# A change to a kernel

A Trainium2 kernel in raw Bass. Each change is traced through the code before it is run; then its result is given, and at the end why.

## The inputs

The reference program's inputs, by name, type and shape:

~~~text
x: float32 [1250, 768]
src: int32 [41250]
dst: int32 [41250]
L0_gnn_W1: float32 [1024, 768]
L0_gnn_att_src1: float32 [8, 128]
L0_gnn_att_dst1: float32 [8, 128]
L0_gnn_b1: float32 [1024]
L0_gnn_W2: float32 [768, 1024]
L0_gnn_att_src2: float32 [1, 768]
L0_gnn_att_dst2: float32 [1, 768]
L0_gnn_b2: float32 [768]
L0_ffn_phi: float32 [4, 1024, 768]
L0_ffn_w1: float32 [4, 768, 384]
L0_ffn_b1: float32 [4, 384]
L0_ffn_w2: float32 [4, 384, 768]
L0_ffn_b2: float32 [4, 768]
~~~

## The kernel

This version passes the check below. Parts that the changes do not touch are left out, as marked.

~~~python
import itertools
import math
import numpy as np
import concourse.bass as bass
from concourse import mybir
F32 = mybir.dt.float32
F16 = mybir.dt.float16
I32 = mybir.dt.int32
ALU = mybir.AluOpType
ACT = mybir.ActivationFunctionType
AX_X = mybir.AxisListType.X
ds = bass.ds
P = 128
N = 1250
NT = -(-N // P)
NP = NT * P
# ... lines 17 to 19 left out
ET = EB * BLOCK
# ... lines 21 to 25 left out
EXPERTS = 4
SLOTS = 1024
HID = 384
KH = HID // P
ST = EXPERTS * SLOTS // P
STE = SLOTS // P
HALF = N // 2
BANK = 512
CHUNKS = ((0, 512), (512, 512), (1024, N - 1024))
GROUP = 36
EDGES = GROUP * P
# ... lines 37 to 39 left out
HALF_PADDED = 628
CHUNKS_HALF = ((0, 512), (512, HALF - 512))
# ... lines 42 to 58 left out
S_PROB = 4096.0
S_COMB = 1.0
# ... lines 61 to 64 left out
def split_product(eng, out, lhs, rhs, first, last):
    (lh, ll), (rh, rl) = lhs, rhs
    eng.matmul(out, lh, rh, start=first, stop=False, skip_group_check=True)
    eng.matmul(out, lh, rl, start=False, stop=False, skip_group_check=True)
    return eng.matmul(out, ll, rh, start=False, stop=last, skip_group_check=True)
def rolled(eng, step, first, loop_from, loop_to, end):
    assert (loop_to - loop_from) % 2 == 0
    for k in range(first, loop_from):
# ... lines 73 to 78 left out
class Memory:
    def __init__(self, nc):
        self.nc, self.at = nc, -(-nc.sbuf_base // 64) * 64
        self.end, self.n = nc.sbuf_usable_end, 0
    def __call__(self, name, shape, dtype):
        size = int(np.prod(shape[1:])) * (2 if dtype == F16 else 4)
        assert self.at + size <= self.end, (name, self.at + size - self.end)
        self.n += 1
        got = self.nc.alloc_sbuf_tensor_at(f"{name}_{self.n}", list(shape), dtype, offset=self.at)
        self.at += -(-size // 64) * 64
        return got
def build(nc, x, edges, w1t, att1, gb1, w2t, att2, gb2, phi, fw1, fb1, fw2, fb2, out):
    mem = Memory(nc)
    taken = []
    def sem(name):
        taken.append(nc.alloc_semaphore(name=name))
        return taken[-1]
# ... lines 96 to 100 left out
    const = constants(nc, mem, sem)
# ... lines 102 to 109 left out
    v2 = [mem(f"v2_{q}", [P, KC, 2], F16) for q in ("hi", "lo")]
    base = mem.at
    xw_both = mem("xw", [P, NT, 2, EXPERTS * HID], F16)
    after_xw = mem.at
    mem.at = after_xw - NT * NP * 4
    ln_c = mem("ln_c", [P, NT, NP], F32)
    assert mem.at == after_xw
    mem.at = after_xw - NT * NP * 4
    pt = mem("pt", [P, NT, 2, NT, P], F16)
    assert mem.at == after_xw
    h1 = mem("h1", [P, HEADS, 2, NP], F16)
    after_h1 = mem.at
    mem.at = after_xw + 2 * NP * 2
# ... lines 123 to 128 left out
    early.at = base
    mem.at = temps
    in_s, in_bias = sem("in_s"), sem("in_bias")
    first_stage(nc, mem, early, sem, const, x, edges, w1t, att1, w2t, att2, gb1, h, nad1, scratch["a1"], s_row1,
                in_s, bias_col, in_bias, v2, ln_c)
    assert early.at <= after_xw
    mem.at = temps
    attend_heads(nc, mem, sem, const, ln_c, h, h1, nad1, s_row1, in_s, bias_col, in_bias, scratch["a1"],
                 scratch["inv"])
    new_part()
    mem.at = after_xw
    x2t = [mem(f"x2t_{q}", [P, KD, NP], F16) for q in ("hi", "lo")]
# ... lines 141 to 143 left out
    mem.at = after_h1
    z = [mem(f"z_{q}", [P, NT, D], F16) for q in ("hi", "lo")]
    in_phi = [sem(f"in_phi{i}") for i in range(2)]
    ph_hi, ph_lo = sem("ph_hi"), sem("ph_lo")
    phf, ph, after_phi = second_layer(nc, mem, sem, const, ln_c, pt, h1t, z, v2, x2t, xw, w2t, fw1, gb2, x,
                                      scratch["a2"], scratch["x1"], phi, in_phi, ph_hi, ph_lo)
    mem.at = temps
    running_max = mem("running_max", [P, NP], F32)
    end_running = mem.at
    hid = [mem(f"hid_{q}", [P, ST, HID], F16) for q in ("hi", "lo")]
# ... lines 154 to 156 left out
    dispatch(nc, mem, sem, const, x2t, xw, phi, fb1, running_max, hid, scratch["logits"], slots_top,
             scratch["row_max"], phf, ph, after_phi, in_phi, ph_hi, ph_lo)
    mem.at = base
    comb = [mem(f"comb_{q}", [P, EXPERTS * KH, NP], F16) for q in ("hi", "lo")]
    end_comb = mem.at
    assert end_comb <= temps
    mem.at = after_top
    slot_sums = mem("slot_sums", [EXPERTS * STRIPS, NP], F32)
    after_sums = mem.at
    mem.at = end_comb
    logits_in = mem("logits_in", [P, STE // 2, 2, HALF], F32)
    wf2 = [mem(f"wf2_{k}", [P, D], F32) for k in range((end_running - mem.at) // (D * 4))]
    assert mem.at <= end_running
    mem.at = after_sums
# ... lines 171 to 174 left out
    mem.at = end_running
    wt2 = [mem(f"wt2_{q}", [P, EXPERTS * KH, D], F16) for q in ("hi", "lo")]
    assert mem.at <= end_hid
    mem.at = after_sums
    expert_outputs(nc, mem, sem, comb, slot_sums, wf2, wt2, in_w2, fb2, scratch["x1"], out)
    assert mem.at <= late_at
def constants(nc, mem, sem):
    ident = mem("ident", [P, P], F32)
    picks = mem("picks", [P, EXPERTS, EXPERTS], F32)
    one = mem("one", [P, 1], F32)
    eps = mem("eps", [P, 1], F32)
    none = mem("none", [P, 1], F32)
    iota = mem("iota", [P, NP], F16)
    zeros = mem("zeros", [P, BANK], F16)
    filled, made = sem("const_filled"), sem("const_made")
    with nc.Block() as block:
        @block.gpsimd
        def _(eng):
            eng.memset(ident[:, :], 0.0).then_inc(filled, 1)
            eng.memset(picks[:, :, :], 0.0).then_inc(filled, 1)
            eng.memset(one[:, :], 1.0).then_inc(made, 1)
            eng.memset(eps[:, :], 1e-5).then_inc(made, 1)
            eng.memset(none[:, :], NONE).then_inc(made, 1)
            eng.memset(zeros[:, :], 0.0).then_inc(made, 1)
            eng.iota(iota[:, :], [[1, NP]], base=0, channel_multiplier=0,
                     allow_small_or_imprecise_dtypes=True).then_inc(made, 1)
            eng.wait_ge(filled, 2)
            eng.affine_select(out=ident[:, :], in_=ident[:, :], compare_op=ALU.not_equal, fill=1.0,
                              base=0, pattern=[[-1, P]], channel_multiplier=1).then_inc(made, 1)
            eng.affine_select(out=picks[:, :, :], in_=picks[:, :, :], compare_op=ALU.not_equal,
                              fill=1.0, base=0, pattern=[[1, EXPERTS], [-1, EXPERTS]],
                              channel_multiplier=0).then_inc(made, 1)
            eng.wait_ge(made, 7)
    return {"ident": ident, "picks": picks, "one": one, "eps": eps, "none": none, "iota": iota, "zeros": zeros}
def first_stage(nc, mem, early, sem, const, rows, edges, w1t, att1, w2t, att2, bias, h, nad, a_rows, s_row, in_s,
                bias_col, in_bias, v2, ln_c):
    XS, XT, RING, PIECE = 4, 3, 3, 6
# ... lines 212 to 218 stand in the diff
    w1f = early("w1f", [P, KD, C1], F32)
    normed = early("normed", [P, 2, D], F32)
    att = early("att", [P, 2, C1], F32)
    early_end = early.at
    early.at = early_at
    attb = early("attb", [P, 2, D], F32)
    w2f = early("w2f", [P, D], F32)
    early.at = early_end
    wt_at = mem.at
    wt = [mem(f"wt_{q}", [P, KD, C1], F16) for q in ("hi", "lo")]
    after_wt = mem.at
    mem.at = wt_at
    lns = mem("lns", [P, N], F32)
    rounded = mem("rounded", [P, HALF], F32)
    above = mem("above", [P, HALF], F32)
    rest = mem("rest", [P, HALF], F32)
    assert mem.at <= after_wt - PIECE * HALF_PADDED * 2 // 32 * 32
    mem.at = after_wt - PIECE * HALF_PADDED * 2 // 32 * 32
    one_src = mem("one_src", [P, RING * PIECE, HALF_PADDED], F16)
    after_rows = mem.at
    upper = mem("upper", [P, ET], F32)
    mem.at = after_rows
    number = mem("number", [P, 3, N], F32)
    after_one = mem.at
    mem.at = after_wt
    within = mem("within", [P, NT, ET], F16)
    ranks = mem("ranks", [P, NT, ET], F16)
    assert mem.at <= after_one
    mem.at = after_one
    weighted = mem("weighted", [P, 2, C1], F32)
    unread = mem("unread", [P, 2, D], F16)
    stats = mem("stats", [P, NT, 2, 6], F32)
    mv = mem("mv", [P, NT, 2], F32)
    dev, inv, rstd = (mem(n, [P, NT], F32) for n in ("dev", "inv", "rstd"))
    a_all = mem("a_all", [P, NT, 2 * HEADS], F32)
    a_src = mem("a_src", [P, HEADS, NT], F32)
    a_turned = mem("a_turned", [HEADS * NT, P], F32)
    v2f = mem("v2f", [P, KC, 2], F32)
    raw = mem("raw", [P, 2, ET], I32)
# ... lines 258 to 273 stand in the diff
    minus_level = mem("minus_level", [P, P], F16)
    in_x, in_w1, in_att, in_attb, in_w2f = (
        [sem(f"fs_in_x{i}") for i in range(XS)], [sem(f"fs_in_w1_{i}") for i in range(KD)], sem("fs_in_att"),
        sem("fs_in_attb"), sem("fs_in_w2"))
    stats_ready, mean_ready, dev_ready, rstd_ready, normed_ready = (
        sem("fs_stats"), sem("fs_mean"), sem("fs_dev"), sem("fs_rstd"), sem("fs_normed"))
    x_turned, x_hi, x_lo = sem("fs_xt"), sem("fs_x_hi"), sem("fs_x_lo")
    wt_hi, wt_lo = sem("fs_wt_hi"), sem("fs_wt_lo")
    h_done, h_read, weighted_ready, a_done, a_read = (
        sem("fs_h"), sem("fs_h_read"), sem("fs_weighted"), sem("fs_a"), sem("fs_a_read"))
    a_turn, a_kept, stored = sem("fs_a_turn"), sem("fs_a_kept"), sem("fs_stored")
    v2_ready, v2_hi, v2_lo = sem("fs_v2"), sem("fs_v2_hi"), sem("fs_v2_lo")
    in_edges, iotas, pads, casts, prep = (
        sem("fs_in_edges"), sem("fs_iotas"), sem("fs_pads"), sem("fs_casts"), sem("fs_prep"))
    ends_turned, top_ready, top_turned = sem("fs_ends_t"), sem("fs_top"), sem("fs_top_t")
    row_ready, bounds_ready, levels = (
# ... lines 290 to 295 stand in the diff
        sem("fs_cleared"), sem("fs_number"), sem("fs_ln_pads"), sem("fs_ln"), sem("fs_out"))
    un = 1.0 / (S_NORM * S_WEIGHT)
    with nc.psum_tensor("fs", [P, 8, BANK], F32) as banks, nc.Block() as block:
        x_out = banks[:, 0:2, :].rearrange("p b n -> p (b n)")
        small = banks[:, 2, :]
        a_out = banks[:, 7, :]
        def h_out(t):
            return banks[:, 3 + 2 * (t % 2):5 + 2 * (t % 2), :].rearrange("p b n -> p (b n)")
        def counts(g):
            return banks[:, ds(2 * (g % 2), 2), :].rearrange("p b n -> p (b n)")[:, 0:HALF]
        def spans(eng, shifts):
            eng.wait_ge(bounds_ready, 2)
            first = 0
            for j in range(NT):
                last = eng.value_load(bounds[0:1, 0, j:j + 1], min_val=1, max_val=MOST)
                shift = eng.value_load(bounds[0:1, 1, j:j + 1], min_val=-GROUP * MOST, max_val=ET) \
                    if shifts else None
                yield j, first, last, shift
                first = last
        def first_column(g, shift):
            return nc.s_assert_within(GROUP * g + shift, 0, ET - 1, skip_runtime_bounds_check_because=(
                "the bounds are clamped to the columns of edges"))
        def place(b, i):
            return ((b + 1) % RING) * PIECE + i
        def ring(b):
            return (b + 1) % RING
        def tile_of(j, g, first):
            later = (g - first + 127) // 128
            return nc.s_assert_within((j + 2) % 3 + (j % 3 - (j + 2) % 3) * later, 0, 2,
                                      skip_runtime_bounds_check_because="it is one of two places")
        @block.sync
        def _(eng):
# ... lines 328 to 348 left out
            eng.dma_start(bias_col[:, :], bias.rearrange("o (h c) -> (o c) h", h=HEADS),
# ... lines 350 to 366 left out
        def _(eng):
            eng.iota(spread[:, :, :], [[1, P], [0, PIECE]], base=0, channel_multiplier=0,
# ... lines 369 to 371 left out
            eng.iota(up[:, :], [[1, ET]], base=1, channel_multiplier=0,
                     allow_small_or_imprecise_dtypes=True).then_inc(iotas, 1)
            eng.iota(down[:, :], [[-1, ET]], base=ET, channel_multiplier=0,
                     allow_small_or_imprecise_dtypes=True).then_inc(iotas, 1)
            eng.iota(tiles[:, :], [[1, NT]], base=0, channel_multiplier=0,
# ... lines 377 to 380 left out
        def _(eng):
            full = [P, NT, ET]
            def tiles_of_edges():
                eng.memset(src[:, ET:ETP], float(NO_NODE)).then_inc(pads, 1)
                eng.memset(dst[:, ET:ETP], float(NO_NODE)).then_inc(pads, 1)
                eng.memset(worth[:, ET:ETP], 1.0).then_inc(pads, 1)
                eng.wait_ge(in_edges, 16)
                eng.tensor_scalar(dst_tile_i[:, :], raw[:, 1, :], P.bit_length() - 1, None,
                                  ALU.arith_shift_right).then_inc(casts, 1)
                eng.wait_ge(casts, 1)
                eng.tensor_copy(dst_tile[:, :], dst_tile_i[:, :]).then_inc(casts, 1)
                eng.wait_ge(casts, 2)
                eng.wait_ge(iotas, 3)
                eng.tensor_tensor(within[:, :, :], dst_tile[:, :].unsqueeze(1).to_broadcast(full),
                                  tiles[:, :].unsqueeze(2).to_broadcast(full), ALU.is_equal).then_inc(prep, 1)
            def ranks_of_blocks(n, rank):
                eng.wait_ge(prep, 2 * n + 1)
                eng.tensor_tensor(ranks[:, :, :], within[:, :, :],
                                  rank[:, :].unsqueeze(1).to_broadcast(full), ALU.mult).then_inc(prep, 1)
            def farthest_ranks(n):
                eng.wait_ge(prep, 2 * n + 2)
                eng.tensor_reduce(ends[:, n * NT:(n + 1) * NT], ranks[:, :, :], AX_X, ALU.max).then_inc(prep, 1)
            def nodes_of_edges():
                eng.tensor_copy(src[:, 0:ET], raw[:, 0, :]).then_inc(casts, 1)
                eng.tensor_copy(dst[:, 0:ET], raw[:, 1, :]).then_inc(casts, 1)
                eng.wait_ge(casts, 4)
                eng.wait_ge(pads, 3)
                eng.tensor_scalar(upper[:, :], src[:, 0:ET], float(HALF), None, ALU.is_ge).then_inc(casts, 1)
                eng.wait_ge(casts, 5)
                eng.tensor_scalar(worth[:, 0:ET], upper[:, :], RADIX - 1.0, 1.0, ALU.mult, ALU.add)\
# ... lines 411 to 416 stand in the diff
            def bounds_of_tiles():
                r = row
                eng.wait_ge(top_turned, 1)
                eng.tensor_scalar(r[:, 0, :], small[0:1, P + NT:P + 2 * NT], -1.0, float(ET),
                                  ALU.mult, ALU.add).then_inc(row_ready, 1)
                eng.wait_ge(row_ready, 1)
                eng.tensor_scalar(r[:, 0, :], r[:, 0, :], float(ET - 1), None, ALU.min).then_inc(row_ready, 1)
                eng.wait_ge(row_ready, 2)
                eng.tensor_scalar(r[:, 1, :], r[:, 0, :], 1.0, None, ALU.add).then_inc(row_ready, 1)
                eng.wait_ge(row_ready, 3)
                eng.tensor_tensor(r[:, 1, :], r[:, 1, :], small[0:1, P:P + NT], ALU.max).then_inc(row_ready, 1)
                eng.wait_ge(row_ready, 4)
                eng.tensor_tensor(r[:, 7, :], r[:, 1, :], r[:, 0, :], ALU.subtract).then_inc(row_ready, 1)
                eng.wait_ge(row_ready, 5)
                eng.tensor_scalar(r[:, 7, :], r[:, 7, :], 1.0 / GROUP, 0.5 - 0.5 / GROUP, ALU.mult, ALU.add)\
                   .then_inc(row_ready, 1)
                eng.wait_ge(row_ready, 6)
                eng.tensor_scalar(r[:, 7, :], r[:, 7, :], ROUND, None, ALU.add).then_inc(row_ready, 1)
                eng.wait_ge(row_ready, 7)
                eng.tensor_scalar(r[:, 2, :], r[:, 7, :], -ROUND, None, ALU.add).then_inc(row_ready, 1)
# ... lines 437 to 443 left out
                eng.scalar_tensor_tensor(r[:, 6, :], r[:, 5, :], -float(GROUP), r[:, 0, :], ALU.mult, ALU.add)\
# ... lines 445 to 478 left out
                eng.tensor_reduce(a_all[:, t, :], weighted[:, :, :].rearrange("p s (h c) -> p (s h) c", c=P),
                                  AX_X, ALU.add).then_inc(a_done, 1)
            def second_weights(k):
                if k == 0:
                    eng.wait_ge(in_attb, 16)
                eng.wait_ge(in_w2f, 16 * (k + 1))
                for n in range(2):
                    if k:
                        eng.wait_ge(v2_ready, 2 * k + n - 1)
                    eng.tensor_tensor_reduce(unread[:, n, :], w2f[:, :], attb[:, n, :], 1.0, 0.0,
                                             ALU.mult, ALU.add, v2f[:, k, n:n + 1]).then_inc(v2_ready, 1)
            def logits():
                eng.wait_ge(a_done, NT)
                eng.tensor_scalar(a_src[:, :, :], a_all[:, :, 0:HEADS].rearrange("p t h -> p h t"),
                                  un, None, ALU.mult).then_inc(a_read, 1)
                eng.tensor_scalar(nad[:, :].rearrange("p (h t) -> p h t", h=HEADS),
                                  a_all[:, :, HEADS:].rearrange("p t h -> p h t"),
                                  -0.8 * un, None, ALU.mult).then_inc(a_read, 1)
            def rows_of(j, g, at, b):
                eng.wait_ge(free, PIECES * g + b + 1)
# ... lines 499 to 505 stand in the diff
                       .then_inc(src_ready, 1)
            def unpack(g, tile):
                lower, upper_half = number[:, ds(tile, 1), 0:HALF], number[:, ds(tile, 1), HALF:N]
                eng.wait_ge(above_ready, g + 2)
                eng.scalar_tensor_tensor(rest[:, :], above[:, :], -RADIX, counts(g + 2), ALU.mult, ALU.add)\
                   .then_inc(bank_read, 1)
                eng.scalar_tensor_tensor(upper_half, above[:, :].unsqueeze(1), float(EDGES // 2), upper_half,
                                         ALU.add, ALU.add).then_inc(number_ready, 1)
                eng.wait_ge(bank_read, g + 3)
                eng.scalar_tensor_tensor(lower, rest[:, :].unsqueeze(1), float(EDGES // 2), lower,
                                         ALU.add, ALU.add).then_inc(number_ready, 1)
            def finish(j):
                eng.wait_ge(ln_ready, j + 1)
                eng.scalar_tensor_tensor(ln_c[:, j, 0:N], lns[:, :], NONE_TIMES, lns[:, :],
                                         ALU.mult, ALU.min).then_inc(out_ready, 1)
            def clear(tile):
                eng.memset(number[:, tile, :], 0.0).then_inc(cleared, 1)
            def low_w1(k):
                eng.wait_ge(wt_hi, k + 1)
                eng.scalar_tensor_tensor(wt[1][:, k, :], w1f[:, k, :], S_WEIGHT, wt[0][:, k, :],
# ... lines 526 to 564 left out
            eng.wait_ge(casts, 7)
            eng.wait_ge(levels, 3)
            eng.memset(from_tile[:, 0:1], 0.0).then_inc(dst_ready, 1)
            for j, first, last, shift in spans(eng, True):
                with eng.Fori(first, last) as g:
                    at = first_column(g, shift)
                    eng.wait_ge(dst_ready, PIECES * g + 1)
                    eng.tensor_scalar(from_tile[:, :], dst[:, ds(at, GROUP)], -float(j * P), None, ALU.add)\
                       .then_inc(from_ready, 1)
                    eng.wait_ge(from_ready, g + 1)
                    for b in range(PIECES):
                        if b == PIECES // 2:
                            eng.wait_ge(cleared, 3 + max(j - 2, 0))
                            unpack(g - 1, tile_of(j, g, first))
# ... lines 579 to 593 left out
            unpack(last - 1, (NT - 1) % 3)
# ... lines 595 to 601 left out
        def _(eng):
            def deviation(t):
                eng.wait_ge(mean_ready, t + 1)
                eng.activation(dev[:, t:t + 1], mv[:, t, 1:2], ACT.Sqrt, bias=const["eps"][:, 0:1])\
                   .then_inc(dev_ready, 1)
            def high_x(t):
# ... lines 608 to 610 left out
                eng.activation(xt[0][:, t % XT, :, :], x_out[:, 0:D].rearrange("p (k n) -> p k n", k=KD),
                               ACT.Copy).then_inc(x_hi, 1)
            def read_h(t):
                eng.wait_ge(h_done, t + 1)
                eng.activation(h[:, :, t:t + 1, :], h_out(t).rearrange("p (h c) -> p h c", h=HEADS).unsqueeze(2),
                               ACT.Copy, scale=un).then_inc(h_read, 1)
            def round_off(g):
                eng.wait_ge(count_done, g + 2)
                eng.activation(rounded[:, :], counts(g + 2), ACT.Copy, bias=ROUND, scale=1.0 / RADIX)\
                   .then_inc(rounded_ready, 1)
                eng.wait_ge(rounded_ready, g + 2)
                eng.wait_ge(number_ready, 2 * g + 4)
                eng.activation(above[:, :], rounded[:, :], ACT.Copy, bias=-ROUND).then_inc(above_ready, 1)
            def log(j, g):
                eng.wait_ge(number_ready, 2 * g + 4)
                if j >= 1:
                    eng.wait_ge(out_ready, j)
                eng.activation(lns[:, :], number[:, j % 3, :], ACT.Ln, bias=const["none"][:, 0:1], scale=2.0)\
                   .then_inc(ln_ready, 1)
            deviation(0)
            deviation(1)
            for k in range(KD):
                eng.wait_ge(in_w1[k], 16)
                eng.activation(wt[0][:, k, :], w1f[:, k, :], ACT.Copy, scale=S_WEIGHT).then_inc(wt_hi, 1)
                if k == 0:
                    high_x(0)
            deviation(2)
            for t in range(NT):
                if t + 1 < NT:
                    high_x(t + 1)
                if t >= 1:
# ... lines 642 to 650 stand in the diff
                    eng.wait_ge(v2_ready, 2 * KC)
                    eng.activation(v2[0][:, :, :], v2f[:, :, :], ACT.Copy, scale=S_TURN).then_inc(v2_hi, 1)
                if j == 2:
                    eng.wait_ge(a_turn, 1)
                    eng.activation(a_turned[:, :], a_out[0:HEADS * NT, 0:P], ACT.Copy).then_inc(a_kept, 1)
                if j >= 1:
                    log(j - 1, first)
            round_off(last - 1)
            log(NT - 1, last)
        @block.tensor
        def _(eng):
            zeros = const["zeros"]
            def turn_x(t):
                eng.wait_ge(normed_ready, t + 1)
                if t >= 1:
                    eng.wait_ge(x_lo, t)
                for k in range(KD):
                    mm = eng.transpose(x_out[:, k * P:(k + 1) * P], normed[:, t % 2, k * P:(k + 1) * P],
                                       const["ident"][:, :])
                mm.then_inc(x_turned, 1)
# ... lines 671 to 683 left out
            eng.matmul(a_out[:, 0:P], zeros[:, 0:P], zeros[:, 0:P], start=True, stop=True)\
               .then_inc(free, 2)
            turn_x(0)
            turn_x(1)
            for t in range(NT):
# ... lines 689 to 691 left out
                if t == 5:
                    eng.wait_ge(prep, 5)
                    eng.transpose(small[0:2 * NT, 0:P], ends[:, :], const["ident"][:, :]).then_inc(ends_turned, 1)
                if t == 7:
                    eng.wait_ge(top_ready, 1)
                    eng.transpose(small[0:1, P:P + 2 * NT], top[:, :], const["ident"][0:2 * NT, 0:2 * NT])\
                       .then_inc(top_turned, 1)
            eng.wait_ge(weighted_ready, NT - 1)
            eng.wait_ge(h_read, NT - 1)
            eng.wait_ge(levels, 3)
            eng.wait_ge(bounds_ready, 2)
            def open_counts(g, stop):
                for a, n in CHUNKS_HALF:
                    mm = eng.matmul(counts(g)[:, a:a + n], minus_level[:, :], level[:, 0:n],
                                    start=True, stop=stop, skip_group_check=True)
                return mm
            eng.matmul(a_out[:, 0:P], zeros[:, 0:P], zeros[:, 0:P], start=True, stop=True).then_inc(bank_read, 1)
            eng.matmul(a_out[:, 0:P], zeros[:, 0:P], zeros[:, 0:P], start=True, stop=True).then_inc(free, 1)
            open_counts(1, True).then_inc(count_done, 1)
            for j, first, last, _ in spans(eng, False):
                if j == 2:
                    eng.wait_ge(a_read, 1)
                    eng.transpose(a_out[0:HEADS * NT, 0:P], a_src[:, :, :].rearrange("p h t -> p (h t)"),
                                  const["ident"][:, :]).then_inc(a_turn, 1)
                with eng.Fori(first, last) as g:
                    eng.wait_ge(bank_read, g + 1)
# ... lines 718 to 725 stand in the diff
                                mm = eng.matmul(counts(g)[:, a:a + n], one_dst[:, ring(b), :, i],
                                                one_src[:, place(b, i), a:a + n], start=False,
                                                stop=b == PIECES - 1 and i == PIECE - 1, skip_group_check=True)
                        if b < PIECES - 1:
                            mm.then_inc(free, 1)
                    mm.then_inc(count_done, 1)
                    eng.matmul(banks[:, 4, 0:2], zeros[:, 0:P], zeros[:, 0:2], start=True, stop=True)\
                       .then_inc(free, 1)
def attend_heads(nc, mem, sem, const, ln_c, h, h1, nad, s_row, in_s, bias_col, in_bias, a_rows, inv_rows):
    STEPS = HEADS * NT
    RING = 3
    base = mem("base", [P, 2, NP], F32)
    q = mem("q", [P, RING, NP], F32)
    pt = mem("pt", [P, NT, NT, P], F32)
    top, neg_top, den, scaled, factor = (
        mem(n, [P, STEPS], F32) for n in ("top", "neg_top", "den", "scaled", "factor"))
    inv = mem("inv", [P, 2, BANK], F32)
    bias_act = mem("bias_act", [P, HEADS], F32)
    CHUNK = len(DST_CHUNKS)
    pads, bias_ready = sem("at_pads"), sem("at_bias")
# ... lines 746 to 755 left out
    def slices(k):
        head, j = divmod(k, NT)
        for c, back, first, units in PRODUCTS[j]:
            if 0 <= head - back < HEADS:
                yield (head - back) * CHUNK + c, first, units
# ... lines 761 to 763 left out
    for k in range(STEPS + NT):
        for g, first, units in slices(k):
            if first + units == NT:
                done_at[k] = g
    with (
        nc.psum_tensor("at_r", [P, 3 * BANK], F32) as rp,
# ... lines 770 to 772 left out
    ):
        @block.sync
        def _(eng):
# ... lines 776 to 799 left out
        def _(eng):
# ... lines 801 to 809 left out
        def _(eng):
            def relu(k):
# ... lines 812 to 815 left out
                eng.activation(rp[:, 0:N], s_row[:, head % 2, 0:N], ACT.Relu, bias=nad[:, k:k + 1],
                               scale=-0.8).then_inc(relu_ready, 1)
            def add_tiny(g):
# ... lines 819 to 821 left out
                eng.activation(scaled[:, at], den[:, at], ACT.Copy, bias=TINY, scale=1.0 / S_ACT)\
                   .then_inc(scaled_ready, 1)
            def high(g):
                head, a, n = chunk_tiles(g)
                eng.wait_ge(bent, g + 1)
                eng.activation(h1[:, head, 0, a * P:(a + n) * P], op[:, g % 2, 0:n * P], ACT.Copy)\
                   .then_inc(h1_hi, 1)
            eng.wait_ge(in_bias, 16)
            eng.activation(bias_act[:, :], bias_col[:, :], ACT.Copy, scale=S_ACT).then_inc(bias_ready, 1)
            relu(0)
            for k in range(STEPS + NT):
                if k + 1 < STEPS:
                    relu(k + 1)
                if k < STEPS:
                    eng.wait_ge(neg_ready, k + 1)
                    eng.activation(q[:, k % RING, 0:N], q[:, k % RING, 0:N], ACT.Exp,
                                   bias=neg_top[:, k:k + 1], accum_out=den[:, k:k + 1]).then_inc(p_ready, 1)
                if 1 <= k <= STEPS:
                    eng.wait_ge(p_turned, 3 * k)
                    eng.activation(pt[:, (k - 1) % NT, 2 * BANK // P:NT, :].rearrange("p t n -> p (t n)"),
                                   tp[:, 2 * BANK:NP], ACT.Copy).then_inc(read_top, 1)
# ... lines 843 to 847 left out
        def _(eng):
            eng.wait_ge(pads, 1)
            eng.wait_ge(bias_ready, 1)
            def logits(k):
                eng.wait_ge(relu_ready, k + 1)
                eng.wait_ge(base_ready, k + 1)
                if k >= RING:
                    eng.wait_ge(p_turned, 3 * (k - RING + 1))
                eng.tensor_tensor_reduce(q[:, k % RING, 0:N], rp[:, 0:N], base[:, k % 2, 0:N], 1.0, -MASK / 2,
# ... lines 857 to 871 left out
            def divide(g):
# ... lines 873 to 875 left out
                place = op[:, g % 2, 0:n * P]
                eng.tensor_tensor(place, place, inv[:, g % 2, 0:n * P], ALU.mult).then_inc(divided, 1)
                eng.wait_ge(divided, g + 1)
                eng.tensor_scalar(place, place, bias_act[:, head:head + 1], 0.0, ALU.add, ALU.max)\
# ... lines 880 to 897 left out
        def _(eng):
            for k in range(STEPS + NT):
                if k < STEPS:
                    eng.wait_ge(p_ready, k + 1)
                    for b, read in enumerate((read_low, read_mid, read_top)):
                        if k >= 1:
                            eng.wait_ge(read, k)
                        for t in range(b * (BANK // P), min((b + 1) * (BANK // P), NT)):
                            mm = eng.transpose(tp[:, t * P:(t + 1) * P], q[:, k % RING, t * P:(t + 1) * P],
                                               const["ident"][:, :])
                        mm.then_inc(p_turned, 1)
                for g, first, units in slices(k):
                    head, a, n = chunk_tiles(g)
                    if first == 0:
                        last = head * NT + a + n
                        for read in (read_low, read_mid, read_top):
                            eng.wait_ge(read, last)
                        if g >= 2:
                            eng.wait_ge(h1_lo, g - 1)
                    for t in range(first, first + units):
                        mm = eng.matmul(op[:, g % 2, 0:n * P], h[:, head, t, :], pt[:, a:a + n, t, :],
                                        start=t == 0, stop=t == NT - 1, skip_group_check=True)
                    if first + units == NT:
                        mm.then_inc(out_done, 1)
def second_layer(nc, mem, sem, const, ln_c, pt, h1t, z, v2, x2t, xw, w2t, fw1, bias, x_in, a_rows, x_out, phi,
                 in_phi, ph_hi, ph_lo):
    RING = 4
# ... lines 925 to 929 left out
    w2f = mem("w2f", [P, RING, D], F32)
    after_staged = mem.at
    mem.at = staged_at
    ew1f = mem("ew1f", [P, 2, W], F32)
    assert mem.at <= after_staged
    mem.at = after_staged
    w2 = [mem(f"w2_{q}", [P, KC, D], F16) for q in ("hi", "lo")]
# ... lines 937 to 940 left out
    mem.at = after_soft - 2 * NP * 4
    ph = [mem(f"ph_{q}", [P, 2, KD, P], F16) for q in ("hi", "lo")]
    phf = mem("phf", [P, 2, KD, P], F32)
    after_phi = mem.at
    mem.at = after_staged
    ew1 = [mem(f"ew1_{q}", [P, KD, W], F16) for q in ("hi", "lo")]
    normed = mem("normed", [P, D], F32)
    assert mem.at <= after_soft
    mem.at = after_soft
# ... lines 950 to 953 left out
        mem(n, [P, NT], F32) for n in ("dcol", "nad", "top", "neg_top", "den", "scaled", "factor"))
# ... lines 955 to 958 left out
    in_w2 = [sem(f"sl_in_w2_{i}") for i in range(RING)]
# ... lines 960 to 977 left out
    with nc.psum_tensor("sl_a", [P, 3, BANK], F32) as turned3, \
# ... lines 979 to 989 left out
        def _(eng):
            for k in range(KC):
                if k >= RING:
                    eng.wait_ge(w2_lo, k - RING + 1)
                eng.dma_start(w2f[:, k % RING, :], w2t[k * P:(k + 1) * P, :]).then_inc(in_w2[k % RING], 16)
# ... lines 995 to 1001 left out
            eng.dma_start(bias_all[:, :], bias.to_broadcast([P, D])).then_inc(in_bias, 16)
# ... lines 1003 to 1024 left out
        def _(eng):
# ... lines 1026 to 1033 left out
        def _(eng):
            def high_z(t):
                eng.wait_ge(z_done, t + 1)
                eng.activation(z_rows(0, t), z_out(t), ACT.Copy, scale=1.0 / S_WEIGHT).then_inc(z_hi, 1)
            def relu(j):
# ... lines 1039 to 1043 left out
                eng.activation(q[:, j % 2, :], s_row[:, :], ACT.Relu, bias=nad[:, j:j + 1], scale=-0.8)\
                   .then_inc(relu_ready, 1)
            def exponential(j):
                eng.wait_ge(neg_ready, j + 1)
                eng.activation(q[:, j % 2, :], q[:, j % 2, :], ACT.Exp, bias=neg_top[:, j:j + 1],
                               accum_out=den[:, j:j + 1]).then_inc(p_ready, 1)
            def high_p(j):
                eng.wait_ge(p_turned, j + 1)
                eng.activation(pt[:, j, 0, :, :].rearrange("p t n -> p (t n)"), turned[:, 0:NP],
                               ACT.Copy, scale=S_PROB).then_inc(pt_hi, 1)
            for k in range(KC):
                eng.wait_ge(in_w2[k % RING], 16 * (k // RING + 1))
                eng.activation(w2[0][:, k, :], w2f[:, k % RING, :], ACT.Copy, scale=S_WEIGHT)\
                   .then_inc(w2_hi, 1)
            eng.wait_ge(a_done, 1)
            for c, (a, n) in enumerate(THIRDS):
                eng.activation(a_row[:, a:a + n], turned3[0:2, c, 0:n], ACT.Copy, scale=unturn)\
# ... lines 1061 to 1078 left out
            def high_ew1(k):
                eng.wait_ge(in_ew1[k % 2], 16 * (k // 2 + 1))
                eng.activation(ew1[0][:, k, :], ew1f[:, k % 2, :], ACT.Copy, scale=S_WEIGHT)\
                   .then_inc(ew1_hi, 1)
            def high_x2(j):
                eng.wait_ge(x2_turned, j + 1)
                eng.activation(x2t[0][:, :, j * P:(j + 1) * P],
                               x2_out[:, 0:D].rearrange("p (k n) -> p k n", k=KD), ACT.Copy)\
                   .then_inc(x2_hi, 1)
            def high_xw(j):
                eng.wait_ge(xw_done, j + 1)
                eng.activation(xw[0][:, j, :], xw_out(j)[:, :], ACT.Copy, scale=to_xw).then_inc(xw_hi, 1)
            for k in range(KD // 2):
                high_ew1(k)
            for j in range(NT):
# ... lines 1094 to 1101 left out
                eng.activation(dev[:, :], mv[:, 1:2], ACT.Sqrt, bias=const["eps"][:, 0:1])\
# ... lines 1103 to 1106 left out
            eng.activation(ph[0][:, 0, :, :], phf[:, 0, :, :], ACT.Copy, scale=S_WEIGHT).then_inc(ph_hi, 1)
# ... lines 1108 to 1111 left out
        def _(eng):
# ... lines 1113 to 1129 left out
            for k in range(KC):
                eng.wait_ge(w2_hi, k + 1)
                eng.scalar_tensor_tensor(w2[1][:, k, :], w2f[:, k % RING, :], S_WEIGHT, w2[0][:, k, :],
# ... lines 1133 to 1163 left out
            def low_x2(j):
                eng.wait_ge(x2_hi, j + 1)
                place = x2t[1][:, :, j * P:(j + 1) * P]
                eng.tensor_tensor(place, x2_out[:, 0:D].rearrange("p (k n) -> p k n", k=KD),
# ... lines 1168 to 1218 left out
        def _(eng):
# ... lines 1220 to 1230 left out
            def turn_p(j):
# ... lines 1232 to 1236 left out
                for t in range(NT):
                    mm = eng.transpose(turned[:, t * P:(t + 1) * P], q[:, j % 2, t * P:(t + 1) * P],
                                       const["ident"][:, :])
# ... lines 1240 to 1260 left out
            def turn_x2(j):
# ... lines 1262 to 1264 left out
                for k in range(KD):
                    mm = eng.transpose(x2_out[:, k * P:(k + 1) * P], normed[:, k * P:(k + 1) * P],
                                       const["ident"][:, :])
# ... lines 1268 to 1290 left out
def dispatch(nc, mem, sem, const, x2t, xw, phi, fb1, running_max, hid, logits, slots_top, max_rows,
# ... lines 1292 to 1294 left out
    pt = [mem(f"pt_{q}", [P, NT, P], F16) for q in ("hi", "lo")]
    bias = mem("bias", [P, EXPERTS * HID], F32)
    assert mem.at <= after_phi - 2 * KD * P * (4 + 4)
    mem.at = after_phi
# ... lines 1299 to 1321 left out
    ):
# ... lines 1323 to 1331 left out
        def _(eng):
            eng.dma_start(bias[:, :], fb1.to_broadcast([P, EXPERTS * HID])).then_inc(in_bias, 16)
            def step(s, u):
                w = (u + 1) % 2
                if more_phi(s):
                    at_least(eng, ph_lo, s)
                    eng.dma_start(phf[:, w, :, :], phi[ds(s + 1, 1), :, :, :]).then_inc(in_phi[w], 16)
                if valid(s):
                    eng.wait_ge(lg_ready, s + 1)
                    eng.dma_start(logits[ds(s, 1), :, :], lg[:, u, :]).then_inc(kept[u], 16)
# ... lines 1342 to 1351 left out
        def _(eng):
# ... lines 1353 to 1358 left out
        def _(eng):
            def step(s, u):
                w = (u + 1) % 2
                if valid(s - 1):
                    eng.wait_ge(turned_ready, s)
                    at_least(eng, h_done, s - 1)
                    eng.activation(pt[0][:, :, :].rearrange("p t n -> p (t n)"), tp[:, 0:NP],
                                   ACT.Copy, scale=S_PROB).then_inc(pt_hi, 1)
                if more_phi(s):
                    eng.wait_ge(in_phi[w], 16 * ((s + 1 - w) // 2 + 1))
                    at_least(eng, l_done, s)
                    eng.activation(ph[0][:, w, :, :], phf[:, w, :, :], ACT.Copy, scale=S_WEIGHT)\
                       .then_inc(ph_hi, 1)
                if valid(s - 2):
                    eng.wait_ge(gel, 4 * (s - 1))
                    at_least(eng, hid_hi, s - 2)
                    eng.activation(th[:, :], g2[:, :], ACT.Tanh, scale=0.7978845608028654)\
                       .then_inc(th_ready, 1)
                if valid(s - 2):
                    eng.wait_ge(twice, s - 1)
                    eng.activation(hid[0][:, ds(s - 2, 1), :], g1[:, :], ACT.Copy, scale=S_ACT / 2)\
                       .then_inc(hid_hi, 1)
                if valid(s):
# ... lines 1382 to 1386 left out
                    eng.activation(lg[:, u, :], lp[:, 0:N], ACT.Copy, scale=1.0 / (S_NORM * S_WEIGHT))\
                       .then_inc(lg_ready, 1)
                if valid(s):
# ... lines 1390 to 1392 left out
                    eng.activation(p[:, u, 0:N], lg[:, u, :], ACT.Exp, bias=neg[:, u:u + 1],
                                   accum_out=den[:, u:u + 1]).then_inc(p_ready, 1)
                if logits_end(s):
                    eng.wait_ge(max_turned2, 1)
                    eng.activation(top_row[:, :], lp[0:NT, NP:NP + P], ACT.Copy, bias=-math.log(S_PROB))\
# ... lines 1398 to 1400 left out
        def _(eng):
            eng.wait_ge(in_bias, 16)
            eng.wait_ge(max_set, 1)
            def step(s, u):
# ... lines 1405 to 1416 left out
                if valid(s - 2):
# ... lines 1418 to 1421 left out
                    eng.scalar_tensor_tensor(g[:, :], hp[:, u, 0:HID], inv[:, u:u + 1],
                                             bias[:, ds(expert * HID, HID)], ALU.mult, ALU.add)\
# ... lines 1424 to 1431 left out
                if valid(s - 2):
# ... lines 1433 to 1437 left out
                    eng.scalar_tensor_tensor(hid[1][:, ds(k, 1), :], g1[:, :], S_ACT / 2,
                                             hid[0][:, ds(k, 1), :], ALU.mult, ALU.subtract)\
# ... lines 1440 to 1467 left out
        def _(eng):
            eng.wait_ge(zeroed, 2)
            def step(s, u):
# ... lines 1471 to 1482 left out
                if valid(s - 1):
                    eng.wait_ge(p_ready, s)
                    at_least(eng, pt_lo, s - 1)
                    for t in range(NT):
                        mm = eng.transpose(tp[:, t * P:(t + 1) * P], p[:, w, t * P:(t + 1) * P],
                                           const["ident"][:, :])
                    mm.then_inc(turned_ready, 1)
                if logits_end(s):
                    eng.wait_ge(max_ready, ST)
                    eng.wait_ge(lg_ready, ST)
                    for t in range(NT):
                        mm = eng.transpose(lp[:, t * P:(t + 1) * P], running_max[:, t * P:(t + 1) * P],
                                           const["ident"][:, :])
# ... lines 1496 to 1498 left out
                if valid(s - 1):
# ... lines 1500 to 1502 left out
                    for t in range(NT):
                        mm = split_product(eng, hp[:, w, 0:HID], [q[:, t, :] for q in pt],
                                           [q[:, t, ds(expert * HID, HID)] for q in xw],
                                           t == 0, t == NT - 1)
                    mm.then_inc(h_done, 1)
                if logits_end(s):
                    eng.wait_ge(max_col, NT)
                    eng.transpose(lp[0:NT, NP:NP + P], top_col[:, :], const["ident"][:, :])\
                       .then_inc(max_turned2, 1)
            run(eng, step)
def combine(nc, mem, sem, top, hid, comb, slot_sums, lt, logits, wf, late_at, fw2, in_w):
    STEPS = STE // 2
    GROUPS = 2 * EXPERTS
    COLS = ((0, 320), (320, HALF - 320))
    p = mem("p", [P, 2, 2, HALF], F32)
    ps = [mem(f"ps_{q}", [P, 2, 2, HALF], F16) for q in ("hi", "lo")]
    ones = mem("ones", [P, STRIP], F16)
    sum_row = mem("sum_row", [P, 2, HALF], F32)
    assert mem.at <= late_at
    mem.at = late_at
# ... lines 1523 to 1532 left out
    def groups(eng, steps, finish):
        def one(G, v, more):
# ... lines 1535 to 1540 left out
        one(0, 0, True)
        one(1, 1, True)
        with eng.Fori(1, GROUPS // 2 - 1) as pair:
            one(2 * pair, 0, True)
            one(2 * pair + 1, 1, True)
        one(GROUPS - 2, 0, True)
        one(GROUPS - 1, 1, False)
# ... lines 1548 to 1551 left out
    ):
        @block.sync
        def _(eng):
            def load(G, v, i):
                at_least(eng, sub_ready, STEPS * (G - 1) + i + 1)
                half, expert = G // EXPERTS, G % EXPERTS
                eng.dma_start(lt[:, i, :, :],
                              logits[ds(expert * STE + 2 * i, 2), :, ds(half * HALF, HALF)]
# ... lines 1560 to 1575 left out
        def _(eng):
# ... lines 1577 to 1582 left out
        def _(eng):
            def step(G, v, i):
# ... lines 1585 to 1590 left out
                eng.activation(ps[0][:, u, :, :], p[:, u, :, :], ACT.Copy).then_inc(hi_ready, 1)
            def finish(G, v):
                half, expert = G // EXPERTS, G % EXPERTS
                for n, (ht, c) in enumerate(BLOCKS):
                    a, w = COLS[c]
                    eng.wait_ge(bank_done, len(BLOCKS) * G + n + 1)
                    eng.activation(comb[0][:, ds(expert * KH + ht, 1), ds(half * HALF + a, w)],
                                   cp[:, n, 0:w], ACT.Copy, scale=unscale).then_inc(c_hi, 1)
                eng.wait_ge(used, STEPS * (G + 1))
                at_least(eng, sums_kept[v], 8 * (G - v))
                for c, (a, w) in enumerate(COLS):
                    eng.activation(sum_row[:, v, a:a + w], sp[:, c, 0:w], ACT.Copy,
                                   scale=S_COMB / S_PROB)\
                       .then_inc(row_read, 1)
                eng.wait_ge(row_read, 2 * G + 2)
                eng.dma_start(sums_dram[ds(expert * STRIPS, STRIPS), ds(half * HALF, HALF)],
# ... lines 1607 to 1609 left out
        def _(eng):
            def subtract(G, i):
# ... lines 1612 to 1616 left out
                eng.tensor_tensor(p[:, u, :, :], lt[:, i, :, :],
                                  top[:, ds(half * HALF, HALF)].unsqueeze(1)
                                  .to_broadcast([P, 2, HALF]), ALU.subtract).then_inc(sub_ready, 1)
# ... lines 1620 to 1631 left out
            def finish(G, v):
                half, expert = G // EXPERTS, G % EXPERTS
                for n, (ht, c) in enumerate(BLOCKS):
                    a, w = COLS[c]
                    eng.wait_ge(c_hi, len(BLOCKS) * G + n + 1)
                    place = (slice(None), ds(expert * KH + ht, 1), ds(half * HALF + a, w))
                    eng.scalar_tensor_tensor(comb[1][place], cp[:, n, 0:w], unscale, comb[0][place],
# ... lines 1639 to 1648 left out
        def _(eng):
            eng.wait_ge(ones_ready, 1)
            def group(G, v):
                expert = G % EXPERTS
                for i in range(STEPS):
                    k = STEPS * G + i
                    eng.wait_ge(lo_ready, k + 1)
                    for n, (ht, c) in enumerate(BLOCKS):
# ... lines 1657 to 1659 left out
                        for s in range(2):
                            last = split_product(
                                eng, cp[:, n, 0:w],
                                [q[:, ds(expert * STE + 2 * i + s, 1), ht * P:(ht + 1) * P] for q in hid],
                                [q[:, i % 2, s, a:a + w] for q in ps],
                                i == 0 and s == 0, i == STEPS - 1 and s == 1)
                        if i == STEPS - 1:
                            last.then_inc(bank_done, 1)
# ... lines 1668 to 1681 left out
def expert_outputs(nc, mem, sem, comb, slot_sums, wf, wt, in_w, fb2, x1, out):
    K = EXPERTS * KH
    G = D // 2
    R = EXPERTS * STRIPS
    bf = mem("bf", [R, D], F32)
    bt = [mem(f"bt_{q}", [R, D], F16) for q in ("hi", "lo")]
    st = [mem(f"st_{q}", [R, NP], F16) for q in ("hi", "lo")]
    ones = mem("ones", [R, 2], F16)
# ... lines 1690 to 1697 left out
    with (
        nc.psum_tensor("eo_y", [P, 2, 2 * BANK], F32) as yp,
        nc.psum_tensor("eo_r", [P, 2, BANK], F32) as rp,
        nc.Block() as block,
    ):
# ... lines 1703 to 1711 left out
        def _(eng):
# ... lines 1713 to 1725 left out
        def _(eng):
            eng.memset(ones[:, :], 1.0).then_inc(ones_ready, 1)
        @block.scalar
        def _(eng):
            eng.wait_ge(in_w, 16 * K)
            for k in range(K):
                eng.activation(wt[0][:, k, :], wf[k][:, :], ACT.Copy, scale=S_WEIGHT).then_inc(wt_hi, 1)
            eng.activation(st[0][:, :], slot_sums[:, :], ACT.Copy).then_inc(small_hi, 1)
            eng.wait_ge(in_b, 16)
            eng.activation(bt[0][:, :], bf[:, :], ACT.Copy, scale=S_WEIGHT).then_inc(small_hi, 1)
        @block.vector
        def _(eng):
# ... lines 1738 to 1760 left out
        def _(eng):
            eng.wait_ge(ones_ready, 1)
            def tile(t, u):
                at_least(eng, y_ready, t - 1)
                for k in range(K):
                    if isinstance(t, int) and t == 0:
                        eng.wait_ge(wt_lo, k + 1)
                    for c in range(2):
                        split_product(eng, yp[:, u, c * BANK:c * BANK + G],
                                      [q[:, k, ds(t * P, P)] for q in comb],
# ... lines 1771 to 1773 left out
                for c in range(2):
                    split_product(eng, yp[:, u, c * BANK:c * BANK + G],
                                  [q[:, ds(t * P, P)] for q in st],
                                  [q[:, c * G:(c + 1) * G] for q in bt], False, True)
                for n, q in enumerate(st):
                    last = eng.matmul(rp[:, u, 0:2], q[:, ds(t * P, P)], ones[:, :],
                                      start=n == 0, stop=n == 1)
                last.then_inc(done, 1)
            rolled(eng, tile, 0, 2, NT, NT)
def kernel(**inputs):
# ... lines 1784 to 1789 left out
    edges[0, :E] = given["src"]
# ... lines 1791 to 1811 left out
~~~

## The check

Each version is built for the chip and then run in the instruction-level simulator with its race detector on. The run must end, and the outputs must be finite and agree with the reference within bounds. A version can fail by a data race, a semaphore race, a deadlock, NaN or inf, wrong values, a read of memory that it has not written, or a refusal by the build. The simulator fills memory that was never written with NaN and refuses most reads of bytes that still belong to an earlier tile.

## Change 1, to the kernel above

~~~diff
--- before.py
+++ after.py
@@ -212,7 +212,8 @@
     PIECES = GROUP // PIECE
     ETP = ET + GROUP
     MOST = NT * -(-ET // GROUP)
-    assert PIECES % RING == 0
+    ON_ACT = (2, 2, 2, 2, 2, 1)
+    assert len(ON_ACT) == PIECES and PIECES % RING == 0
     early_at = early.at
     xs = early("xs", [P, XS, D], F32)
     xt = [early(f"xt_{q}", [P, XT, KD, P], F16) for q in ("hi", "lo")]
@@ -258,16 +259,24 @@
     src = mem("src", [P, ETP], F32)
     worth = mem("worth", [P, ETP], F32)
     dst = mem("dst", [P, ETP], F16)
+    at_tiles = mem.at
     dst_tile_i = mem("dst_tile_i", [P, ET], I32)
     dst_tile = mem("dst_tile", [P, ET], F16)
     up = mem("up", [P, ET], F16)
     down = mem("down", [P, ET], F16)
+    after_tiles = mem.at
+    mem.at = at_tiles
+    minus_src = mem("minus_src", [P, ETP], F32)
+    minus_worth = mem("minus_worth", [P, ETP], F32)
+    assert mem.at <= after_tiles
+    mem.at = after_tiles
     tiles = mem("tiles", [P, NT], F16)
     ends = mem("ends", [P, 2 * NT], F32)
     top = mem("top", [2 * NT, 1], F32)
     row = mem("row", [1, 8, NT], F32)
     bounds = mem("bounds", [1, 2, NT], I32)
     one_dst = mem("one_dst", [P, RING, P, PIECE], F16)
+    apart = mem("apart", [P, 2, HALF_PADDED], F16)
     spread = mem("spread", [P, P, PIECE], F16)
     from_tile = mem("from_tile", [P, GROUP], F16)
     level = mem("level", [P, BANK], F16)
@@ -290,6 +299,7 @@
         sem("fs_row"), sem("fs_bounds"), sem("fs_levels"))
     src_ready, from_ready, dst_ready, free = (
         sem("fs_src"), sem("fs_from"), sem("fs_dst"), sem("fs_free"))
+    apart_ready, act_ready, minus_ready = sem("fs_apart"), sem("fs_act"), sem("fs_minus")
     count_done, rounded_ready, above_ready, bank_read = (
         sem("fs_count"), sem("fs_rounded"), sem("fs_above"), sem("fs_bank_read"))
     cleared, number_ready, ln_pads, ln_ready, out_ready = (
@@ -411,6 +421,9 @@
                    .then_inc(casts, 1)
                 eng.scalar_tensor_tensor(src[:, 0:ET], upper[:, :], -float(HALF), src[:, 0:ET],
                                          ALU.mult, ALU.add).then_inc(casts, 1)
+                eng.wait_ge(casts, 7)
+                eng.tensor_scalar(minus_src[:, :], src[:, :], -1.0, None, ALU.mult).then_inc(minus_ready, 1)
+                eng.tensor_scalar(minus_worth[:, :], worth[:, :], -1.0, None, ALU.mult).then_inc(minus_ready, 1)
             def farthest():
                 eng.wait_ge(ends_turned, 1)
                 eng.tensor_reduce(top[:, :], small[0:2 * NT, 0:P], AX_X, ALU.max).then_inc(top_ready, 1)
@@ -499,7 +512,7 @@
                 eng.tensor_tensor(one_dst[:, ring(b), :, :], spread[:, :, :],
                                   from_tile[:, b * PIECE:(b + 1) * PIECE].unsqueeze(1)
                                   .to_broadcast([P, P, PIECE]), ALU.is_equal).then_inc(dst_ready, 1)
-                for i in range(PIECE):
+                for i in range(PIECE - ON_ACT[b]):
                     col = at + (b * PIECE + i)
                     eng.tensor_scalar(one_src[:, place(b, i), 0:HALF], const["iota"][:, 0:HALF],
                                       src[:, ds(col, 1)], worth[:, ds(col, 1)], ALU.is_equal, ALU.mult)\
@@ -642,9 +655,25 @@
                     read_h(t - 1)
                 if t + 3 < NT:
                     deviation(t + 3)
-            for j, first, last, _ in spans(eng, False):
+            eng.wait_ge(minus_ready, 2)
+            eng.activation(apart[:, 0, 0:1], const["one"][:, 0:1], ACT.Copy).then_inc(act_ready, 2)
+            for j, first, last, shift in spans(eng, True):
                 with eng.Fori(first, last) as g:
-                    round_off(g - 1)
+                    at = first_column(g, shift)
+                    for b in range(PIECES):
+                        if b == PIECES // 2:
+                            round_off(g - 1)
+                        eng.wait_ge(free, PIECES * g + b + 1)
+                        for i in range(PIECE - ON_ACT[b], PIECE):
+                            k = sum(ON_ACT[0:b]) + i - (PIECE - ON_ACT[b])
+                            col = at + (b * PIECE + i)
+                            eng.wait_ge(act_ready, sum(ON_ACT) * g + (k + 1 if k else 2))
+                            eng.activation(apart[:, k % 2, 0:HALF], const["iota"][:, 0:HALF],
+                                           ACT.Abs, bias=minus_src[:, ds(col, 1)]).then_inc(apart_ready, 1)
+                            eng.wait_ge(apart_ready, sum(ON_ACT) * g + k + 1)
+                            eng.activation(one_src[:, place(b, i), 0:HALF], apart[:, k % 2, 0:HALF],
+                                           ACT.Relu, bias=worth[:, ds(col, 1)],
+                                           scale=minus_worth[:, ds(col, 1)]).then_inc(act_ready, 1)
                 if j == 0:
                     read_h(NT - 1)
                 if j == KC + 1:
@@ -718,8 +747,12 @@
                     open_counts(g, False)
                     for b in range(PIECES):
                         for i in range(PIECE):
-                            if i % 3 == 0:
-                                eng.wait_ge(src_ready, GROUP * g + (b * PIECE + i + 3))
+                            own = PIECE - ON_ACT[b]
+                            if i == 0 or i == 2:
+                                eng.wait_ge(src_ready, (GROUP - sum(ON_ACT)) * g
+                                            + (b * PIECE - sum(ON_ACT[0:b]) + (2 if i == 0 else own)))
+                            if i >= own:
+                                eng.wait_ge(act_ready, sum(ON_ACT) * g + (sum(ON_ACT[0:b]) + i - own + 3))
                             if i == 0:
                                 eng.wait_ge(dst_ready, PIECES * g + (b + 2))
                             for a, n in CHUNKS_HALF:
~~~

### Trace

**Step 1. The hunks in order.**
1. `ON_ACT = (2, 2, 2, 2, 2, 1)`: 11 of a group's 36 source rows go to ScalarE. PIECES = 6, PIECE = 6, RING = 3.
2. `minus_src` and `minus_worth` (F32, ETP columns) overlay `dst_tile_i`, `dst_tile`, `up`, `down`. New buffer `apart`, 2 × 628 F16.
3. Semaphores `apart_ready`, `act_ready`, `minus_ready`.
4. `nodes_of_edges` gains two VectorE negations.
5. `rows_of` writes only `PIECE - ON_ACT[b]` rows per piece.
6. ScalarE loops over pieces, builds its rows with Abs then Relu, and runs `round_off(g - 1)` at b = 3.
7. TensorE waits are recounted for `src_ready` and `act_ready`.

**Step 2. The overlay.** The old buffers take 4 + 2 + 2 + 2 = 10·ET bytes, and the new ones 8·(ET + 36). ET must be about 144 or more; `assert mem.at <= after_tiles` checks this, but ET is left out.

Could a live value be overwritten? `dst_tile_i` is read by the copy that raises `casts` to 2. `dst_tile` is read by the `within` compare, and `up`/`down` (passed as `rank`) by `ranks_of_blocks`. All readers are VectorE, as is the new writer. `nodes_of_edges` takes casts 3 to 7 after `tiles_of_edges` took 1 and 2. Whether it is called after `ranks_of_blocks(1, down)` stands in lines left out (526 to 564). The definition order, tiles, ranks, farthest ranks, nodes, suggests it. If so, `farthest_ranks` waits `prep, 2 * n + 2`, so even the last rank read has completed. Nothing printed contradicts that order, but it remains unseen.

GpSimd's `up`, `down` and `tiles` iotas: `wait_ge(iotas, 3)` precedes the VectorE work; line 377 with the third increment is left out.

**Step 3. Are the negations' inputs complete?** Casts: 1 `dst_tile_i`, 2 `dst_tile`, 3 and 4 the two copies, 5 `upper`, 6 `worth`, 7 `src`. The added `wait_ge(casts, 7)` covers both inputs, and `wait_ge(pads, 3)` earlier in the function covers columns ET to ETP. ScalarE waits `minus_ready, 2`, which only both negations can meet, so its direct reads of `worth` are ordered too.

**Step 4. Row values.** Abs gives |iota − src|. Relu gives relu(worth − worth·distance): `worth` at distance 0, zero at distance 1 or more. Real sources lie in 0..624, exact in F16 since integers to 2048 are exact. A pad column uses NO_NODE, which an F16 `dst` already holds; F16 rounding of such a distance would not bring it near zero if NO_NODE is far outside the range, as its name says. The value is left out. The Trainium skill's ScalarE page gives func(scale·in + bias) with scale and bias as per-partition pointer operands, and lists abs and relu in every table set. The F32 [P,1] operands fit. `at` comes from the same `first_column` as VectorE uses, so `at + 35` stays at most ET + 34, inside ETP.

**Step 5. The two slots of `apart`.** The seed raises `act_ready` to 2. After row k of group g it is 2 + 11g + k + 1.
- g = 0, k = 0: waits 2, the seed write, which shares slot 0.
- k = 1: waits 2; slot 1 is new.
- k = 2: waits 3, so row 0's Relu has read slot 0.
- k = 10: waits 11, so row 8 is done.
- g = 1, k = 0: slot 0 was last used by k = 10 of g = 0; the wait is 13 = 2 + 11, all done.
- g = 1, k = 1: the previous row 11g + 0 need not be done; slot 1's last reader, k = 9, is covered by 13.

The Relu waits `apart_ready` 11g + k + 1, exactly its own Abs. One engine makes all increments, in FIFO order.

**Step 6. TensorE waits.** VectorE now makes 25 rows a group. For b = 0: i = 0 waits 25g + 2, two rows; i = 2 waits 25g + 4, all own rows; i = 4 waits `act_ready` 11g + 3, the first Relu; i = 5 waits 11g + 4. For b = 3: 18 − 6 + 2 = 14, then 16; `act_ready` 6 + 3 = 9, the seventh ScalarE row. For b = 5: 30 − 10 + 2 = 22, then 25; i = 5 waits 11g + 13, all eleven. Each matmul's row is written first.

**Step 7. Overwriting `one_src`.** ScalarE waits `free, PIECES * g + b + 1` like VectorE. `free` starts at 2, then 3, and gains one per piece. For b = 3, g = 0 the wait is 4: piece 0, also ring slot 1, has been read. For b = 0, g = 1 it is 7: piece 3 of group 0 has been read.

Could ScalarE write before older data there is dead? Slot 0 (7536 bytes) overlies `wt`, except its last 16 bytes, which lie over `within` as slot 1 does; b = 2 writes it after `free` = 3, which comes from a matmul issued behind all uses of `wt`, and MATMULs complete in program order. Slots 1 and 2 lie over `within` and `ranks`, which VectorE reads. With `free` = 2 given early, `free` alone would not order this. `spans` first executes `eng.wait_ge(bounds_ready, 2)`; bounds follow `top_turned`, which follows `ends_turned`, which follows `wait_ge(prep, 5)`. All rank reads are complete.

**Step 8. A cycle from moving `round_off`?** VectorE stops at b = 3 in `unpack(g - 1)` for `above_ready` g + 1. ScalarE, before its b = 3, calls `round_off(g - 1)`, waiting `count_done` g + 1: TensorE finished group g − 1 (for g = 0, the opening `open_counts(1, True)`). Group g − 1 needs only rows both engines issued earlier. ScalarE's b = 0..2 need `free` up to 6g + 3, complete once group g − 1 and its tail matmul finish. Its `number_ready` wait 2g + 2 corresponds to `unpack(g - 2)`, in the previous VectorE trip. TensorE's `bank_read` g + 1 comes from that same unpack. After `round_off`, b = 3 waits 6g + 4, piece 0 of g, whose rows both engines have already made. At the end, `round_off(last - 1)` waits for the final group, all of whose rows precede it. No cycle appears.

After a tile's loop ScalarE runs `log(j - 1, first)`, needing `unpack(first - 1)`, made inside VectorE's same tile loop. VectorE's `finish` call sites are left out; inside its loop ScalarE has no wait on `out_ready`, which `finish` raises.

**Step 9. PSUM and space.** `round_off` reads `counts(g + 1)` while TensorE fills `counts(g)`: banks 0–1 against 2–3 by parity, guarded by the unchanged `bank_read`. `read_h(NT - 1)` uses banks 5 and 6, untouched by counts. `apart` adds 2 × 628 × 2 = 2512 bytes; the total cannot be formed from the printed lines. Three semaphores are added against the 256 on the core, of which some are reserved.

**Step 10. Forecast.** Every new count matches its producer. The riskiest new access is ScalarE's early write into `one_src` above `within` and `ranks`, closed by `eng.wait_ge(bounds_ready, 2)`. The remaining risk is the unseen call order of `nodes_of_edges` and the space left. The version is expected to pass.

Verdict before the run: it passes the check (chance of passing: 83 in 100).

### Result

The version passed the check. It also gave the right result on a Trainium2 chip.

## Why change 1 passed

A near version failed with a data race:

~~~text
RaceCondition: Single-core race (core 0)
WRITE(apart_56_142) without proper synchronization with prior op READ(apart_56_142) which is Activation instruction #60, but this WRITE is only synchronized with Activation instructions through #59.
Prior Instruction I-4150 : ACT Activation out=[dt.float16@one_src_24_110_set+3140:[[11304, 128], [1, 625]]] in=[dt.float16@apart_56_142_set:[[1256, 128], [1, 625]], dt.float32@worth_42_128_set:R[Activation_tmp_4146][[360, 128], [1, 1]], dt.float32@minus_worth_49_135_set:R[Activation_tmp_4148][[360, 128], [1, 1]], 0] func=ActivationFunctionType.Relu  update:S[fs_act]++1
[cut]
~~~

From that version to this one:

~~~diff
--- before.py
+++ after.py
@@ -668,5 +668,5 @@
                             k = sum(ON_ACT[0:b]) + i - (PIECE - ON_ACT[b])
                             col = at + (b * PIECE + i)
-                            eng.wait_ge(act_ready, sum(ON_ACT) * g + k + 1)
+                            eng.wait_ge(act_ready, sum(ON_ACT) * g + (k + 1 if k else 2))
                             eng.activation(apart[:, k % 2, 0:HALF], const["iota"][:, 0:HALF],
                                            ACT.Abs, bias=minus_src[:, ds(col, 1)]).then_inc(apart_ready, 1)
~~~

The likeliest break is the reuse of `apart` from one group to the next. `ON_ACT` sums to 11, an odd number, and the slot is `k % 2`. So row k = 10 ends one group in slot 0 and k = 0 opens the next in slot 0 as well.

The seed activation adds 2 to `act_ready`, so after g full groups it is 11g + 2. The line `(k + 1 if k else 2)` makes k = 0 wait for exactly that, when every earlier Relu has finished. For k ≥ 1, 11g + k + 1 covers rows through k − 2 of this group, the last users of the same slot; for k = 1 it covers the whole previous group.

The near version waited 11g + 1 at k = 0, one increment short. Its message fits: the prior op reads `apart` with no offset (slot 0) and writes `one_src_24_110_set+3140`, and 3140 = 5 × 628 is place 5. With slot 0 that is b = 5, i = 5, k = 10. The pending write, likely the Abs of k = 0, was synchronized "through #59", while the Relu is "#60".

The rule comes from the message: issue order on ScalarE does not count as order between that read and the write; a wait or an explicit drain must cover it. Whether the near version harms a chip was not run.

The trace in hindsight. Step 5 decided it: "g = 1, k = 0: slot 0 was last used by k = 10 of g = 0; the wait is 13 = 2 + 11", exactly the line the near version lacked. Step 10 named the write over `within` and `ranks` as riskiest instead.



Steps 2, 4 and 8 leaned on left-out lines. Step 4 took the size of `NO_NODE` from its name, and said so. Step 2 guessed when `nodes_of_edges` is called. Step 8 ties `number_ready` 2g + 2 to `unpack(g - 2)`; the printed increments give only 2g by then, so a seed of 2 must stand unseen, which the step did not say.

The pass settles the space and the overlay order for this run. The message's 360-column `worth` gives ET = 324, above the 144 of step 2.

To carry over. When a two-slot buffer is indexed by a row counter that restarts each loop trip, check the first row's wait against the last row of the previous trip: an odd row count puts both in one slot, and the usual two-rows-back count is then one short.
